# A change to a kernel

A Trainium2 kernel in raw Bass. Each change is traced through the code before it is run; then its result is given, and at the end why.

## The inputs

From the reference program:

~~~python
kernel_name = 'mk_prb_d2_jaxref_r4_7cb4f4'
~~~

The reference program's inputs, by name, type and shape:

~~~text
L0_attn_input_sequence: float32 [2, 2048, 256]
L0_attn_steps_raw: float32 [64]
L0_attn_G_raw: float32 [64]
L0_attn_A_raw: float32 [64]
L0_attn_B_mat: float32 [64, 256, 2]
L0_attn_C_mat: float32 [256, 64, 2]
L0_attn_D_vec: float32 [256]
L0_ffn_weights: float32 [256, 256]
L0_ffn_scale: float32 [256]
L0_ffn_bias: float32 [256]
L1_attn_W_qkv: float32 [256, 768]
L1_attn_b_qkv: float32 [768]
L1_attn_W_out: float32 [256, 256]
L1_attn_b_out: float32 [256]
L1_ffn_ln1_w: float32 [256]
L1_ffn_ln2_w: float32 [256]
L1_ffn_wqkv: float32 [384, 256]
L1_ffn_wo: float32 [256, 256]
L1_ffn_gate_w: float32 [8, 256]
L1_ffn_w13: float32 [8, 1024, 256]
L1_ffn_w2: float32 [8, 256, 512]
~~~

## The kernel

This version passes the check below. Parts that the changes do not touch are left out, as marked.

~~~python
from contextlib import ExitStack
import concourse.bass as bass
from concourse import mybir
ALU = mybir.AluOpType
ACT = mybir.ActivationFunctionType
AX = mybir.AxisListType
F32 = mybir.dt.float32
BF16 = mybir.dt.bfloat16
ds = bass.ds
P = 128
B, L, D = 2, 2048, 256
TOK = B * L
KD = D // P
TPB = 4
BT = TPB * P
NBLK = TOK // BT
# ... lines 17 to 23 left out
HEADS, HD = 16, 16
# ... lines 25 to 27 left out
KV = 4
VW = 32
AUG = 15
# ... lines 31 to 36 left out
NE, FFN = 8, 512
FT = FFN // P
SCALE = HD ** -0.5
class Chain:
    def __init__(self, eng, sem):
        self.eng, self.sem, self.start, self.n = eng, sem, 0, 0
    def did(self, ins):
        ins.then_inc(self.sem, 1)
        self.n += 1
    def settle(self):
        self.eng.wait_ge(self.sem, self.start + self.n)
    def enter(self, i, per):
        self.first, self.per = self.start + self.n, per
        self.start, self.n = i * per + self.first, 0
    def leave(self, times):
        assert self.n == self.per, (self.n, self.per)
        self.start, self.n = self.first + times * self.per, 0
def front(nc, A, M):
    with ExitStack() as ctx:
        def sb(name, shape, dt=F32):
            return ctx.enter_context(nc.sbuf_tensor(name, shape, dt))
        def sem(name):
            return nc.alloc_semaphore(name)
        x_in = [sb(f"f_x{s}", [P, TPB, D]) for s in range(2)]
# ... lines 61 to 65 left out
        rs = sb("f_rs", [P, TPB])
# ... lines 67 to 72 left out
        ident, xnT, f1, f2, pw = M["ident"], M["xnT"], M["f1"], M["f2"], M["pw"]
        s_const, s_const2 = sem("front_consts_loaded"), sem("front_params_loaded")
        s_x = [sem(f"front_x_loaded{s}") for s in range(2)]
# ... lines 76 to 79 left out
        s_dve, s_exp, s_arg, s_tanh, s_cf = (sem("front_dve"), sem("front_exp"), sem("front_tanh_arg"),
                                             sem("front_tanh"), sem("front_coefs"))
        AHEAD = 2 * KD
        x_d = A["x"].rearrange("b (n p) d -> p (b n) d", p=P)
        block = ctx.enter_context(nc.Block())
        @block.sync
        def _(sp):
            for c, name in enumerate(("steps", "G", "A")):
                for half in range(2):
                    sp.dma_start(par[64 * half:64 * half + 64, c:c + 1],
                                 A[name].rearrange("(p a) -> p a", a=1)).then_inc(s_const2, 16)
            with sp.Fori(0, NBLK // 2) as ip:
                for s in range(2):
                    sp.wait_ge(s_xfree, ip * 2 + (s + 1))
                    sp.dma_start(x_in[s][:, :, :], x_d[:, ds((ip * 2 + s) * TPB, TPB), :]).then_inc(s_x[s], 16)
        @block.gpsimd
        def _(pool):
            pool.dma_start(ident[:, :], A["c_ident"]).then_inc(s_const, 16)
            pool.dma_start(b_mat[:, :, :], A["b_mat"].rearrange("(k p) m -> p k m", p=P)).then_inc(s_const, 16)
        C = {n: cf[:, i:i + 1] for i, n in enumerate(
# ... lines 100 to 148 left out
            ch.did(v.tensor_scalar(C["A"], par[:, 2:3], 0.0, None, ALU.max))
# ... lines 150 to 223 left out
        def sb(name, shape, dt=F32):
            return ctx.enter_context(nc.sbuf_tensor(name, shape, dt))
# ... lines 226 to 228 left out
        s_dve = nc.alloc_semaphore("rec_dve")
        block = ctx.enter_context(nc.Block())
# ... lines 231 to 281 left out
def middle(nc, A, M):
    with ExitStack() as ctx:
        def sb(name, shape, dt=F32):
            return ctx.enter_context(nc.sbuf_tensor(name, shape, dt))
        def sem(name):
            return nc.alloc_semaphore(name)
        ps, ident, xnT, y = M["ps"], M["ident"], M["xnT"], M["f2"]
        x_in = [sb(f"m_x{s}", [P, TPB, D]) for s in range(2)]
# ... lines 290 to 296 left out
        hT = sb("m_hT", [P, KD, BT])
        sq = sb("m_sq", [P, TPB, D])
# ... lines 299 to 304 left out
        rs = sb("m_rs", [P, 2, TPB])
# ... lines 306 to 321 left out
        part = [sb(f"m_part{i}", [P, 3, BT], BF16) for i in range(2)]
        s_w = sem("mid_weights_loaded")
        s_wp = sem("mid_weights_prepared")
        s_x = [sem(f"mid_x_loaded{s}") for s in range(2)]
# ... lines 326 to 328 left out
        s_sq, s_h = sem("mid_squares_summed"), sem("mid_h_ready")
        s_xt, s_xT = sem("mid_xn_transposed"), sem("mid_xT_ready")
        s_ht, s_hT = sem("mid_h_transposed"), sem("mid_hT_ready")
# ... lines 332 to 335 left out
        s_st = [sem(f"mid_rows_stored{s}") for s in range(2)]
# ... lines 337 to 339 left out
        s_dve, s_act, s_zero = sem("mid_dve"), sem("mid_act"), sem("mid_zeroed")
# ... lines 341 to 348 left out
        block = ctx.enter_context(nc.Block())
        @block.gpsimd
        def _(pool):
            nc.gpsimd.memset(va[:, :, :, :], 0.0)
            nc.gpsimd.memset(vb[:, :, :, :], 0.0).then_inc(s_zero, 1)
            pool.wait_ge(s_zero, 1)
            nc.gpsimd.memset(va[:, :, :, HD:HD + 1], 1.0)
            nc.gpsimd.memset(vb[:, :, :, HD:HD + 1], 1.0).then_inc(s_zero, 1)
            with pool.Fori(0, NBLK // 2) as ip:
                for s in range(2):
                    blk = ip * 2 + s
                    pool.wait_ge(s_x1, blk + 1)
                    pool.dma_start(x_in[s][:, :, :], x_d[:, ds(blk * TPB, TPB), :]).then_inc(s_x[s], 16)
# ... lines 362 to 475 left out
        def _(act):
# ... lines 477 to 479 left out
            with act.Fori(0, NBLK // 2) as ip:
                for s in range(2):
                    blk = ip * 2 + s
                    for k in range(KD):
                        act.wait_ge(s_f, blk * KD + (k + 1))
                        sc.activation(f[:, k, :], ps[2 + k][:, :], ACT.Identity, bias=cols[:, k, 2:3],
                                      scale=cols[:, k, 1:2]).then_inc(s_fs, 1)
# ... lines 487 to 505 left out
                    for m in range(4):
                        act.wait_ge(s_pr, blk * 13 + (m + 1))
                        act.wait_ge(s_r, blk * NS + (m + 1))
                        sc.activation(xf[(s * NS + m) % 2][:, :], ps[BANK[m]][:, :], ACT.Identity,
                                      bias=(baq[:, m:m + 1] if m < 2 else ba[:, m:m + 1]),
                                      scale=(SCALE if m < 2 else 1.0)).then_inc(s_pa, 1)
                        act.wait_ge(s_pa, blk * 4 + (m + 5))
                        parts(m)
                        if m == 1:
                            for k in range(KD):
                                act.wait_ge(s_ht, blk * KD + (k + 1))
                                sc.activation(hT[:, k, :], ps[2 + k][:, :], ACT.Copy,
                                              scale=cols[:, k, 3:4]).then_inc(s_hT, 1)
# ... lines 519 to 522 left out
        def _(dve):
# ... lines 524 to 535 left out
            with dve.Fori(0, NBLK // 2) as ip:
                b = ip // 2
                ch.enter(ip, 2 * (2 * KD + 2 * TPB + 2 + 3))
                for s in range(2):
# ... lines 540 to 603 left out
                    for m in range(4, NS):
# ... lines 605 to 607 left out
                        sc = SCALE if m < 6 else 1.0
# ... lines 609 to 649 left out
        for at, what in [t for t in todo if t[0] == u]:
# ... lines 651 to 668 left out
    for i, (what, _) in enumerate(out):
# ... lines 670 to 673 left out
def attention(nc, A, M):
    with ExitStack() as ctx:
        def sb(name, shape, dt=F32):
            return ctx.enter_context(nc.sbuf_tensor(name, shape, dt))
        def sem(name):
            return nc.alloc_semaphore(name)
        ps, ident = M["ps"], M["ident"]
# ... lines 681 to 697 left out
        ps_o, ps_t = ps[6], ps[7]
        ps_tb = ps_t.bitcast(BF16)
        turned = ps_t.rearrange("p (j h c) -> p j h c", j=4, h=GH)
        s_c, s_z = sem("att_consts_loaded"), sem("att_zeroed")
# ... lines 702 to 706 left out
        s_sc = sem("att_scored")
        s_ex = sem("att_exp_done")
        s_pv = sem("att_value_product")
        s_oe = sem("att_out_copied")
        s_tt = sem("att_turned")
# ... lines 712 to 718 stand in the diff
        USES = NQB + 1
# ... lines 720 to 722 left out
        def run(eng, step):
# ... lines 724 to 740 left out
        LAST_TURNS = {n: uses_in(WORK)[("turn", n)] for n in range(NQB)}
        block = ctx.enter_context(nc.Block())
        @block.sync
        def _(sp):
            def load(r, i):
# ... lines 746 to 752 left out
                for n in range(NPROD):
                    at = AUG + n * HD
# ... lines 755 to 760 left out
                if second:
                    sp.dma_start(q_op[o][0:AUG, :, :], A["c_qb"]).then_inc(s_q[o], 16)
                    sp.dma_start(k_op[o][0:AUG, 0, :], A["c_kb"]).then_inc(s_q[o], 16)
                    sp.dma_start(v_op[o][:, :, 0:VW],
                                 vb_d[:, ds(b * KT, KT), ds(g * VW, VW)]).then_inc(s_v[o], 16)
                else:
                    sp.dma_start(q_op[o][0:AUG, :, :], A["c_qa"][:, ds(g * GH, GH), :]).then_inc(s_q[o], 16)
                    sp.dma_start(k_op[o][0:AUG, :, :], A["c_ka"][:, ds(g * GH, GH), :]).then_inc(s_q[o], 16)
                    sp.dma_start(v_op[o][:, :, :],
                                 va_d[:, ds(b * KT, KT), ds(g * GH * VW, GH * VW)]).then_inc(s_v[o], 16)
            def rows(r, i, use):
                sp.wait_ge(s_te, use + 2)
                for c in range(3):
                    sp.dma_start(q_op[r % 3][MROW + c:MROW + c + 1, :, :].rearrange("o h (k p) -> o (h k) p", p=P),
                                 mrow[:, c, :]
                                 ).then_inc(s_mr[r % 3], 16)
            for o in range(2):
                sp.sem_inc(s_os[o], 16)
            for dst, src in ((identb, "c_identb"), (mask_q, "c_maskq"), (mask_k, "c_maskk")):
                sp.dma_start(dst[:, :], A[src]).then_inc(s_c, 16)
# ... lines 781 to 783 left out
            def step(r, i):
                t = r + i * 3
                if r + 2 < STEPS:
                    sp.wait_ge(s_pv, before(t, NSC) + NPB)
                    load(r + 2, i)
                tb = t - NGB if r >= NGB else t
                b, g = tb // NG, tb % NG
                ao = M["ao_d"][r // NGB].rearrange("(k p) c -> p k c", p=P)
                for (what, n), use in uses_in(work_of(r)).items():
                    if what == "rows":
                        rows(r + 1, i, uses_before(t) + use)
                    else:
                        sp.wait_ge(s_te, uses_before(t) + (use + 2))
                        sp.dma_start(ao[:, ds(b * KT + n * 4, 4), ds(g * (GH * HD), GH * HD)],
                                     o_row[n % 2][:, :, :]).then_inc(s_os[n % 2], 16)
            run(sp, step)
            for o in range(2):
                sp.wait_ge(s_os[o], STEPS * NQB // 2 * 16 + 16)
# ... lines 802 to 807 stand in the diff
            pe.sem_inc(s_pv, NPB)
            pe.wait_ge(s_c, 48)
            pe.wait_ge(s_z, 1)
# ... lines 811 to 824 left out
            def turn_rows(n_step, use):
                pe.wait_ge(s_mp, n_step + 1)
                pe.wait_ge(s_te, use + 1)
                for c in range(3):
                    ins = pe.transpose(ps_tb[:, c * P:(c + 1) * P], mpart[:, c, :], identb[:, :])
                ins.then_inc(s_tt, 1)
# ... lines 831 to 836 left out
            def step(r, i):
# ... lines 838 to 844 left out
                for what, n in work:
# ... lines 846 to 849 left out
                    elif what == "score":
# ... lines 851 to 853 left out
                        pe.wait_ge(s_ex, before(t, NSC) + (n + 1))
# ... lines 855 to 859 left out
                        ins.then_inc(s_sc, 1)
                    elif what == "value":
# ... lines 862 to 865 left out
                        pe.wait_ge(s_ex, before(t, NSC) + (n + 1 + SCORES_AHEAD))
# ... lines 867 to 878 left out
        def _(act):
            act.sem_inc(s_ex, SCORES_AHEAD)
            act.sem_inc(s_oe, 1)
            def step(r, i):
                t = r + i * 3
                for what, n in work_of(r):
# ... lines 885 to 891 left out
                    elif what == "value" and (n + 1 == NSC or tiles[n + 1][0] != tiles[n][0]):
                        qb = tiles[n][0]
                        act.wait_ge(s_pv, before(t, NSC) + (n + 1 + NPB))
                        at = (uses_before(t) + LAST_TURNS[qb - 2] if qb >= 2
                              else uses_before(t) - USES + LAST_TURNS[qb + 2])
                        act.wait_ge(s_tt, at + (1 + TURNS_AHEAD))
                        nc.scalar.activation(o_sb[qb % 2][:, :], ps_o[:, :], ACT.Copy).then_inc(s_oe, 1)
            run(act, step)
        @block.vector
        def _(dve):
            v = nc.vector
            ch = Chain(dve, s_dve)
            dve.sem_inc(s_md, MAXES_AHEAD)
            dve.sem_inc(s_te, 1)
            dve.wait_ge(s_z, 1)
# ... lines 907 to 912 left out
            def rows(t, use, link, settle):
# ... lines 914 to 926 left out
                v.tensor_tensor(mpart[:, 2, 0:n], mrest[:, :], mpart[:, 1, 0:n], ALU.subtract).then_inc(s_mp, 1)
# ... lines 928 to 935 left out
            def step(r, i):
# ... lines 937 to 954 left out
            for r0 in (0, NGB):
# ... lines 956 to 961 left out
                step(r0 + 7, 0)
def after(nc, A, M):
    with ExitStack() as ctx:
        def sb(name, shape, dt=F32):
# ... lines 966 to 973 stand in the diff
        aoT = [sb(f"p_aoT{a}", [P, KD, BT]) for a in range(2)]
        w = [sb(f"p_w{a}", [P, KD, D]) for a in range(2)]
# ... lines 976 to 991 stand in the diff
        s_pj, s_xp = sem("post_projected"), sem("post_residual_ready")
        s_sq, s_ms, s_sd = sem("post_squares_summed"), sem("post_mean_square"), sem("post_rms_ready")
# ... lines 994 to 1000 stand in the diff
        block = ctx.enter_context(nc.Block())
        @block.sync
        def _(sp):
# ... lines 1004 to 1014 stand in the diff
                    sp.wait_ge(s_xp, blk + 1)
                    for tile, d in zip((ao[0][s], ao[1][s], x1[s], xn[s]), rows):
                        sp.dma_start(tile[:, :, :], d[:, ds(blk * TPB, TPB), :]).then_inc(s_in[s], 16)
# ... lines 1018 to 1026 stand in the diff
                    blk = ip * 2 + s
                    pe.wait_ge(s_in[s], ip * 64 + 64)
# ... lines 1029 to 1042 left out
                    pe.wait_ge(s_h, blk + 1)
                    for k in range(KD):
                        for j in range(TPB):
                            ins = pe.transpose(ps[k][:, j * P:(j + 1) * P], h2[:, j, k * P:(k + 1) * P], ident[:, :])
# ... lines 1047 to 1053 stand in the diff
                    for j in range(TPB):
                        ins = pe.transpose(ps[3][:, j * P:(j + 1) * P], lgT[:, j * P:(j + 1) * P], ident[:, :])
                    ins.then_inc(s_lx, 1)
                    pe.wait_ge(s_lg, blk + 1)
# ... lines 1058 to 1064 stand in the diff
                    for a in range(2):
                        for k in range(KD):
                            act.wait_ge(s_at, blk * 4 + (2 * a + k + 1))
                            sc.activation(aoT[a][:, k, :], ps[2 * a + k][:, :], ACT.Copy).then_inc(s_aoT, 1)
                    act.wait_ge(s_xp, blk + 3)
                    for j in range(TPB):
                        ins = sc.activation(sq[:, j, :], xp[:, j, :], ACT.Square, accum_out=ms[:, j:j + 1])
                    ins.then_inc(s_sq, 1)
                    act.wait_ge(s_ms, blk + 1)
# ... lines 1074 to 1091 stand in the diff
                    blk = ip * 2 + s
                    dve.wait_ge(s_in[s], ip * 64 + 64)
# ... lines 1094 to 1107 left out
                    v.tensor_tensor(res[:, ds(blk * TPB, TPB), :], r[:, :, :], xp[:, :, :], ALU.add).then_inc(s_xp, 1)
                    dve.wait_ge(s_sq, blk + 1)
                    v.tensor_scalar(msv[:, :], ms[:, :], 1.0 / D, LN_EPS, ALU.mult, ALU.add).then_inc(s_ms, 1)
# ... lines 1111 to 1131 stand in the diff
            step(v.tensor_tensor(pr[:, :, :], ex[:, :, :], wide(rsm), ALU.mult))
            ranks = rank[:, :].unsqueeze(1).to_broadcast([P, NT, NE])
            def first_of_largest(m, one, p):
                step(v.tensor_reduce(m[:, :], p[:, :, :], AX.X, ALU.max))
                step(v.tensor_tensor(eq[:, :, :], p[:, :, :], wide(m), ALU.is_equal))
# ... lines 1137 to 1247 stand in the diff
            return nc.dram_tensor(name, shape, dt).ap()
        M = {"x1_d": dram("x1_rows", (TOK, D)), "xn_d": dram("xn_rows", (TOK, D)),
# ... lines 1250 to 1255 stand in the diff
        M["ident"] = ctx.enter_context(nc.sbuf_tensor("ident", [P, P], F32))
        with ExitStack() as first:
            def sb(name, shape, dt=F32):
                return first.enter_context(nc.sbuf_tensor(name, shape, dt))
# ... lines 1260 to 1266 left out
        if stage == 1:
            s_o = nc.alloc_semaphore("dbg")
            with nc.Block() as block:
                @block.sync
                def _(sp):
                    sp.dma_start(out, M["x1_d"]).then_inc(s_o, 16)
                    sp.wait_ge(s_o, 16)
            return
        attention(nc, A, M)
        if stage == 2:
            s_o = nc.alloc_semaphore("dbg")
            with nc.Block() as block:
                @block.sync
                def _(sp):
                    sp.dma_start(out[0:2048], M["ao_d"][0][2048:]).then_inc(s_o, 16)
# ... lines 1282 to 1297 stand in the diff
    inv = (1.0 / 10000.0 ** (np.arange(0, HD, 2, dtype=np.float32) / np.float32(HD))).astype(np.float32)
    ang = (np.arange(L, dtype=np.float32)[:, None] * inv[None, :]).astype(np.float32)
    emb = np.concatenate([ang, ang], axis=1).T
    sign = np.where(np.arange(HD) < HD // 2, -1.0, 1.0).astype(np.float32)[:, None]
# ... lines 1302 to 1307 left out
    pos = np.arange(L)
# ... lines 1309 to 1322 left out
def kernel(**inputs):
# ... lines 1324 to 1345 left out
    feed, A = {}, {}
    for name, a in arrays.items():
        a = _np.ascontiguousarray(a)
        feed[f"in_{name}"] = a
        A[name] = nc.dram_tensor(f"in_{name}", a.shape, _mybir.dt.from_np(a.dtype), kind="ExternalInput").ap()
# ... lines 1351 to 1354 left out
~~~

## The check

Each version is built for the chip and then run in the instruction-level simulator with its race detector on. The run must end, and the outputs must be finite and agree with the reference within bounds. A version can fail by a data race, a semaphore race, a deadlock, NaN or inf, wrong values, a read of memory that it has not written, or a refusal by the build. The simulator fills memory that was never written with NaN and refuses most reads of bytes that still belong to an earlier tile.

## Change 1, to the kernel above

~~~diff
--- before.py
+++ after.py
@@ -712,7 +712,8 @@
         s_te = sem("att_turned_taken")
         s_mp = sem("att_max_parts_ready")
         s_os = [sem(f"att_rows_stored{i}") for i in range(2)]
-        s_dve = sem("att_dve")
+        s_dve, s_zs = sem("att_dve"), sem("att_zeros_stored")
+        zeros = sb("a_zeros", [P, 4, D])
         MAXES_AHEAD, SCORES_AHEAD, TURNS_AHEAD = 2, 2, NQB + 1
         tiles, maxes = score_tiles(), max_tiles()
         NSC, NMX = len(tiles), len(maxes)
@@ -802,6 +803,12 @@
         @block.gpsimd
         def _(pool):
             nc.gpsimd.memset(mpart[:, :, :], 0.0).then_inc(s_z, 1)
+            nc.gpsimd.memset(zeros[:, :, :], 0.0).then_inc(s_z, 1)
+            pool.wait_ge(s_z, 2)
+            hs = M["hs_d"].rearrange("(n p) d -> p n d", p=P)
+            for n in range(0, NTILES, 4):
+                pool.dma_start(hs[:, n:n + 4, :], zeros[:, :, :]).then_inc(s_zs, 16)
+            pool.wait_ge(s_zs, NTILES // 4 * 16)
         @block.tensor
         def _(pe):
             pe.sem_inc(s_tt, TURNS_AHEAD)
@@ -966,8 +973,7 @@
             return ctx.enter_context(nc.sbuf_tensor(name, shape, dt))
         def sem(name):
             return nc.alloc_semaphore(name)
-        ps, ident, res, h2T, wts = M["ps"], M["ident"], M["res"], M["h2T"], M["wts"]
-        NT = TOK // P
+        ps, ident, res, h2r, lg = M["ps"], M["ident"], M["res"], M["h2_rows"], M["logits"]
         ao = [[sb(f"p_ao{a}{s}", [P, TPB, D]) for s in range(2)] for a in range(2)]
         x1 = [sb(f"p_x1{s}", [P, TPB, D]) for s in range(2)]
         xn = [sb(f"p_xn{s}", [P, TPB, D]) for s in range(2)]
@@ -976,16 +982,13 @@
         bo = sb("p_bo", [P, D])
         xp = sb("p_xp", [P, TPB, D])
         r = sb("p_r", [P, TPB, D])
-        sq = sb("p_sq", [P, TPB, D])
+        sq = sb("p_sq", [P, TPB, D], BF16)
         h2 = sb("p_h2", [P, TPB, D])
+        h2T = sb("p_h2T", [P, KD, BT])
         ms, msv, sd, rs = (sb(f"p_{n}", [P, TPB]) for n in ("ms", "msv", "sd", "rs"))
-        ln2 = sb("p_ln2", [P, KD])
+        ln2 = sb("p_ln2", [P, D])
         gate = sb("p_gate", [P, KD, NE])
         lgT = sb("p_lgT", [P, BT])
-        lg = sb("p_lg", [P, NT, NE])
-        rank = sb("p_rank", [P, NE])
-        ex, pr, eq, one1, one2, p2 = (sb(f"p_{n}", [P, NT, NE]) for n in ("ex", "pr", "eq", "one1", "one2", "p2"))
-        m1, m2, rk, sm, rsm = (sb(f"p_{n}", [P, NT]) for n in ("m1", "m2", "rk", "sm", "rsm"))
         s_w, s_z = sem("post_weights_loaded"), sem("post_zeroed")
         s_in = [sem(f"post_rows_loaded{s}") for s in range(2)]
         s_at, s_aoT = sem("post_attention_turned"), sem("post_aoT_ready")
@@ -994,7 +997,7 @@
         s_h, s_ht, s_hT = sem("post_h_ready"), sem("post_h_turned"), sem("post_hT_ready")
         s_lt, s_lc, s_lx, s_lg = (sem("post_logits_transposed"), sem("post_logits_copied"),
                                   sem("post_logits_turned"), sem("post_logits_ready"))
-        s_arg, s_ex = sem("post_exp_argument"), sem("post_exp")
+        s_hk = sem("post_h_kept")
         s_dve = sem("post_dve")
         rows = [M["ao_d"][0], M["ao_d"][1], M["x1_d"], M["xn_d"]]
         rows = [d.rearrange("(n p) d -> p n d", p=P) for d in rows]
@@ -1004,11 +1007,10 @@
             for dst, src in ((w[0][:, :, :], A["w_out"].rearrange("(k p) m -> p k m", p=P)),
                              (w[1][:, :, :], A["wo"].rearrange("(k p) m -> p k m", p=P)),
                              (gate[:, :, :], A["gate"].rearrange("(k p) m -> p k m", p=P)),
-                             (ln2[:, :], A["ln2"].rearrange("(k p) -> p k", p=P)),
-                             (bo[:, :], A["b_out"].partition_broadcast(P)),
-                             (rank[:, :], A["c_rank"])):
-                with nc.allow_non_contiguous_dma(reason="a vector, one feature per partition"):
-                    sp.dma_start(dst, src).then_inc(s_w, 16)
+                             (ln2[:, :], A["ln2"].partition_broadcast(P)),
+                             (bo[:, :], A["b_out"].partition_broadcast(P))):
+                sp.dma_start(dst, src).then_inc(s_w, 16)
+            sp.dma_start(M["w13"][:, :, :], A["w13"].rearrange("e (k p) m -> p (e k) m", p=P)).then_inc(M["s_w13"], 16)
             with sp.Fori(0, NBLK // 2) as ip:
                 for s in range(2):
                     blk = ip * 2 + s
@@ -1018,9 +1020,13 @@
         @block.gpsimd
         def _(pool):
             nc.gpsimd.memset(lgT[:, :], 0.0).then_inc(s_z, 1)
+            pool.sem_inc(s_hk, 1)
+            with pool.Fori(0, NBLK) as blk:
+                pool.wait_ge(s_h, blk + 1)
+                nc.gpsimd.tensor_copy(h2r[:, ds(blk * TPB, TPB), :], h2[:, :, :]).then_inc(s_hk, 1)
         @block.tensor
         def _(pe):
-            pe.wait_ge(s_w, 96)
+            pe.wait_ge(s_w, 80)
             pe.wait_ge(s_z, 1)
             with pe.Fori(0, NBLK // 2) as ip:
                 for s in range(2):
@@ -1047,7 +1053,7 @@
                         ins.then_inc(s_ht, 1)
                     pe.wait_ge(s_hT, blk * KD + KD)
                     for k in range(KD):
-                        ins = pe.matmul(ps[2][0:NE, :], gate[:, k, :], h2T[:, k, ds(blk * BT, BT)],
+                        ins = pe.matmul(ps[2][0:NE, :], gate[:, k, :], h2T[:, k, :],
                                         start=(k == 0), stop=(k == KD - 1))
                     ins.then_inc(s_lt, 1)
                     pe.wait_ge(s_lc, blk + 1)
@@ -1058,7 +1064,7 @@
         @block.scalar
         def _(act):
             sc = nc.scalar
-            act.wait_ge(s_w, 96)
+            act.wait_ge(s_w, 80)
             with act.Fori(0, NBLK // 2) as ip:
                 for s in range(2):
                     blk = ip * 2 + s
@@ -1074,18 +1080,15 @@
                     sc.activation(sd[:, :], msv[:, :], ACT.Sqrt).then_inc(s_sd, 1)
                     for k in range(KD):
                         act.wait_ge(s_ht, blk * KD + (k + 1))
-                        sc.activation(h2T[:, k, ds(blk * BT, BT)], ps[k][:, :], ACT.Copy,
-                                      scale=ln2[:, k:k + 1]).then_inc(s_hT, 1)
+                        sc.activation(h2T[:, k, :], ps[k][:, :], ACT.Copy).then_inc(s_hT, 1)
                     act.wait_ge(s_lt, blk + 1)
                     sc.activation(lgT[0:NE, :], ps[2][0:NE, :], ACT.Copy).then_inc(s_lc, 1)
-            act.wait_ge(s_arg, 1)
-            sc.activation(ex[:, :, :], ex[:, :, :], ACT.Exp).then_inc(s_ex, 1)
         @block.vector
         def _(dve):
             v = nc.vector
             ch = Chain(dve, s_dve)
             dve.sem_inc(s_xp, 2)
-            dve.wait_ge(s_w, 96)
+            dve.wait_ge(s_w, 80)
             with dve.Fori(0, NBLK // 2) as ip:
                 ch.enter(ip, 2 * 6)
                 for s in range(2):
@@ -1111,21 +1114,88 @@
                     dve.wait_ge(s_sd, blk + 1)
                     ch.did(v.reciprocal(rs[:, :], sd[:, :]))
                     ch.settle()
+                    dve.wait_ge(s_hk, blk + 1)
                     for j in range(TPB):
-                        ins = v.tensor_scalar(h2[:, j, :], xp[:, j, :], rs[:, j:j + 1], None, ALU.mult)
+                        ins = v.scalar_tensor_tensor(h2[:, j, :], xp[:, j, :], rs[:, j:j + 1], ln2[:, :],
+                                                     ALU.mult, ALU.mult)
                     ins.then_inc(s_h, 1)
                     dve.wait_ge(s_lx, blk + 1)
                     v.tensor_copy(lg[:, ds(blk * TPB, TPB), :],
                                   ps[3].rearrange("p (j e) -> p j e", j=TPB)[:, :, 0:NE]).then_inc(s_lg, 1)
             ch.leave(NBLK // 2)
-            dve.wait_ge(s_lg, NBLK)
+TR = P
+NTILES = TOK * 2 // TR + NE
+PER = TOK // TR
+def route(nc, A, M):
+    with ExitStack() as ctx:
+        def sb(name, shape, dt=F32):
+            return ctx.enter_context(nc.sbuf_tensor(name, shape, dt))
+        def sem(name):
+            return nc.alloc_semaphore(name)
+        ps, lg, h2r, pos, wt = M["ps"], M["logits"], M["h2_rows"], M["pos"], M["wt"]
+        NT = TOK // P
+        rank = sb("r_rank", [P, NE])
+        steps = sb("r_steps", [P, NE, PER])
+        tiles = sb("r_tiles", [P, NTILES])
+        upper = sb("r_upper", [P, P])
+        ones = sb("r_ones", [P, NE * NT])
+        ex, pr, eq, p2 = (sb(f"r_{n}", [P, NT, NE]) for n in ("ex", "pr", "eq", "p2"))
+        one = [sb(f"r_one{n}", [P, NT, NE]) for n in range(2)]
+        m = [sb(f"r_m{n}", [P, NT]) for n in range(2)]
+        rk, sm, rsm = (sb(f"r_{n}", [P, NT]) for n in ("rk", "sm", "rsm"))
+        sel = sb("r_sel", [P, NE, NT])
+        cum = sb("r_cum", [P, NE, NT])
+        tot, base, full, need, end, count = (sb(f"r_{n}", [P, NE]) for n in
+                                             ("tot", "base", "full", "need", "end", "count"))
+        more = sb("r_more", [P, NE, PER])
+        at = sb("r_at", [P, NTILES, NE])
+        et = sb("r_et", [P, NTILES])
+        posf = [sb(f"r_posf{n}", [P, NT]) for n in range(2)]
+        s_w = sem("route_consts_loaded")
+        s_arg, s_ex = sem("route_exp_argument"), sem("route_exp")
+        s_tot, s_cnt = sem("route_totals_ready"), sem("route_counts_ready")
+        s_pos, s_sc = sem("route_places_ready"), sem("route_rows_scattered")
+        s_one, s_dve = sem("route_ones"), sem("route_dve")
+        block = ctx.enter_context(nc.Block())
+        @block.sync
+        def _(sp):
+            for dst, src in ((rank[:, :], "c_rank"), (steps[:, :, :], "c_steps"), (tiles[:, :], "c_tiles"),
+                             (upper[:, :], "c_upper")):
+                sp.dma_start(dst, A[src]).then_inc(s_w, 16)
+            sp.dma_start(M["w2"][:, :, :], A["w2"].rearrange("e (k p) m -> p (e k) m", p=P)).then_inc(M["s_w2"], 16)
+        @block.scalar
+        def _(act):
+            act.wait_ge(s_arg, 1)
+            nc.scalar.activation(ex[:, :, :], ex[:, :, :], ACT.Exp).then_inc(s_ex, 1)
+        @block.tensor
+        def _(pe):
+            pe.wait_ge(s_w, 64)
+            pe.wait_ge(s_one, 1)
+            pe.wait_ge(s_tot, 1)
+            pe.matmul(ps[0][:, 0:NE], upper[:, :], tot[:, :], start=True, stop=True).then_inc(s_cnt, 1)
+            pe.matmul(ps[1][:, 0:NE], ones[:, 0:P], tot[:, :], start=True, stop=True).then_inc(s_cnt, 1)
+        @block.gpsimd
+        def _(pool):
+            nc.gpsimd.memset(ones[:, :], 1.0).then_inc(s_one, 1)
+            pool.wait_ge(s_pos, 1)
+            for n in range(NT):
+                for c in range(2):
+                    pool.indirect_dma_start(
+                        out=M["hs_d"], out_offset=bass.IndirectOffsetOnAxis(ap=pos[c][:, n:n + 1], axis=0),
+                        in_=h2r[:, n, :], in_offset=None).then_inc(s_sc, 16)
+            pool.wait_ge(s_sc, NT * 2 * 16)
+        @block.vector
+        def _(dve):
+            v = nc.vector
+            ch = Chain(dve, s_dve)
             def wide(t):
                 return t[:, :].unsqueeze(2).to_broadcast([P, NT, NE])
             def step(ins):
                 ch.did(ins)
                 ch.settle()
-            step(v.tensor_reduce(m1[:, :], lg[:, :, :], AX.X, ALU.max))
-            v.tensor_tensor(ex[:, :, :], lg[:, :, :], wide(m1), ALU.subtract).then_inc(s_arg, 1)
+            dve.wait_ge(s_w, 64)
+            step(v.tensor_reduce(m[0][:, :], lg[:, :, :], AX.X, ALU.max))
+            v.tensor_tensor(ex[:, :, :], lg[:, :, :], wide(m[0]), ALU.subtract).then_inc(s_arg, 1)
             dve.wait_ge(s_ex, 1)
             step(v.tensor_reduce(sm[:, :], ex[:, :, :], AX.X, ALU.add))
             step(v.reciprocal(rsm[:, :], sm[:, :]))
@@ -1137,111 +1207,244 @@
                 step(v.tensor_tensor(eq[:, :, :], eq[:, :, :], ranks, ALU.mult))
                 step(v.tensor_reduce(rk[:, :], eq[:, :, :], AX.X, ALU.max))
                 step(v.tensor_tensor(one[:, :, :], eq[:, :, :], wide(rk), ALU.is_equal))
-            first_of_largest(m1, one1, pr)
-            step(v.scalar_tensor_tensor(p2[:, :, :], one1[:, :, :], -2.0, pr[:, :, :], ALU.mult, ALU.add))
-            first_of_largest(m2, one2, p2)
-            step(v.tensor_tensor(sm[:, :], m1[:, :], m2[:, :], ALU.add))
+            first_of_largest(m[0], one[0], pr)
+            step(v.scalar_tensor_tensor(p2[:, :, :], one[0][:, :, :], -2.0, pr[:, :, :], ALU.mult, ALU.add))
+            first_of_largest(m[1], one[1], p2)
+            step(v.tensor_tensor(sm[:, :], m[0][:, :], m[1][:, :], ALU.add))
             step(v.reciprocal(rsm[:, :], sm[:, :]))
-            step(v.tensor_tensor(eq[:, :, :], one1[:, :, :], one2[:, :, :], ALU.add))
-            step(v.tensor_tensor(eq[:, :, :], eq[:, :, :], pr[:, :, :], ALU.mult))
-            step(v.tensor_tensor(wts[:, :, :], eq[:, :, :], wide(rsm), ALU.mult))
+            for c in range(2):
+                step(v.tensor_tensor(wt[c][:, :], m[c][:, :], rsm[:, :], ALU.mult))
+            dve.wait_ge(s_one, 1)
+            step(v.tensor_tensor(sel[:, :, :].rearrange("p e n -> p n e"), one[0][:, :, :], one[1][:, :, :], ALU.add))
+            step(v.tensor_tensor_scan(cum[:, :, :].rearrange("p e n -> p (e n)"), ones[:, :],
+                                      sel[:, :, :].rearrange("p e n -> p (e n)"), 0.0, ALU.mult, ALU.add))
+            step(v.tensor_copy(tot[:, 0:1], cum[:, 0:1, NT - 1]))
+            v.tensor_tensor(tot[:, 1:], cum[:, 1:, NT - 1], cum[:, 0:NE - 1, NT - 1], ALU.subtract).then_inc(s_tot, 1)
+            dve.wait_ge(s_cnt, 2)
+            step(v.tensor_copy(count[:, :], ps[1][:, 0:NE]))
+            step(v.tensor_tensor(more[:, :, :], count[:, :].unsqueeze(2).to_broadcast([P, NE, PER]), steps[:, :, :],
+                                 ALU.is_gt))
+            step(v.tensor_reduce(need[:, :], more[:, :, :], AX.X, ALU.add))
+            step(v.tensor_tensor_scan(end[:, :], ones[:, 0:NE], need[:, :], 0.0, ALU.mult, ALU.add))
+            step(v.tensor_tensor(full[:, :], end[:, :], need[:, :], ALU.subtract))
+            step(v.scalar_tensor_tensor(base[:, :], full[:, :], float(TR), ps[0][:, 0:NE], ALU.mult, ALU.add))
+            step(v.tensor_scalar(base[:, :], base[:, :], -1.0, None, ALU.add))
+            step(v.tensor_tensor(base[:, 1:], base[:, 1:], cum[:, 0:NE - 1, NT - 1], ALU.subtract))
+            step(v.tensor_tensor(cum[:, :, :], cum[:, :, :], base[:, :].unsqueeze(2).to_broadcast([P, NE, NT]),
+                                 ALU.add))
+            for c in range(2):
+                step(v.tensor_tensor(eq[:, :, :], one[c][:, :, :], cum[:, :, :].rearrange("p e n -> p n e"), ALU.mult))
+                step(v.tensor_reduce(posf[c][:, :], eq[:, :, :], AX.X, ALU.add))
+                step(v.tensor_copy(pos[c][:, :], posf[c][:, :]))
+            dve.sem_inc(s_pos, 1)
+            step(v.tensor_tensor(at[:, :, :], tiles[:, :].unsqueeze(2).to_broadcast([P, NTILES, NE]),
+                                 end[:, :].unsqueeze(1).to_broadcast([P, NTILES, NE]), ALU.is_ge))
+            step(v.tensor_reduce(et[:, :], at[:, :, :], AX.X, ALU.add))
+            step(v.tensor_scalar(et[:, :], et[:, :], float(NE - 1), None, ALU.min))
+            step(v.tensor_copy(M["tile_expert"][:, :], et[:, :]))
 def experts(nc, A, M, out):
     with ExitStack() as ctx:
         def sb(name, shape, dt=F32):
             return ctx.enter_context(nc.sbuf_tensor(name, shape, dt))
         def sem(name):
             return nc.alloc_semaphore(name)
-        ps, res, h2T, wts = M["ps"], M["res"], M["h2T"], M["wts"]
-        w13 = [sb(f"e_w13{s}", [P, KD, 2 * FFN]) for s in range(2)]
-        w2 = [sb(f"e_w2{s}", [P, FT, D]) for s in range(2)]
-        act_out = [sb(f"e_silu{i}", [P, BT]) for i in range(2)]
-        g = [sb(f"e_g{s}", [P, FT, BT]) for s in range(2)]
-        s_w = [sem(f"exp_weights_loaded{s}") for s in range(2)]
-        s_up, s_si = sem("exp_up_ready"), sem("exp_silu_ready")
-        s_gp = sem("exp_product_ready")
-        s_dn = sem("exp_down_ready")
-        s_acc = sem("exp_added")
-        s_out = sem("exp_stored")
-        DOWN_AHEAD = (NBLK + 2) * TPB
-        out_v = out.rearrange("(n p) d -> p n d", p=P)
+        ps, ident, w13, w2 = M["ps"], M["ident"], M["w13"], M["w2"]
+        x_in = [sb(f"e_x{s}", [P, D]) for s in range(2)]
+        hT = [sb(f"e_hT{s}", [P, KD, P]) for s in range(2)]
+        si = [sb(f"e_silu{s}", [P, FFN]) for s in range(2)]
+        g = [sb(f"e_g{s}", [P, FFN]) for s in range(2)]
+        gT = [sb(f"e_gT{s}", [P, FT, P]) for s in range(2)]
+        y = [sb(f"e_y{s}", [P, D]) for s in range(2)]
+        ps_g, ps_u, ps_t = ps[0:2], ps[2:4], ps[4:6]
+        ps_h, ps_y = ps[6], ps[7]
+        s_x = [sem(f"exp_rows_loaded{s}") for s in range(2)]
+        s_ht, s_hT = sem("exp_rows_turned"), sem("exp_hT_ready")
+        s_up, s_si, s_g = sem("exp_up_ready"), sem("exp_silu_ready"), sem("exp_product_ready")
+        s_gt, s_gT = sem("exp_product_turned"), sem("exp_gT_ready")
+        s_dn, s_y = sem("exp_down_ready"), sem("exp_result_copied")
+        s_st = [sem(f"exp_results_stored{s}") for s in range(2)]
+        AHEAD = 2
+        hs_d = M["hs_d"].rearrange("(n p) d -> p n d", p=P)
+        ys_d = M["ys_d"].rearrange("(n p) d -> p n d", p=P)
         block = ctx.enter_context(nc.Block())
         @block.sync
         def _(sp):
-            with sp.Fori(0, NE // 2) as ep:
-                for es in range(2):
-                    sp.wait_ge(s_dn, (ep * 2 + es) * (NBLK * TPB) + (DOWN_AHEAD - NBLK * TPB))
-                    e = ds(ep * 2 + es, 1)
-                    sp.dma_start(w13[es][:, :, :], A["w13"][e, :, :].rearrange("o (k p) m -> p (o k) m", p=P)
-                                 ).then_inc(s_w[es], 16)
-                    sp.dma_start(w2[es][:, :, :], A["w2"][e, :, :].rearrange("o (k p) m -> p (o k) m", p=P)
-                                 ).then_inc(s_w[es], 16)
-            for blk in range(NBLK):
-                sp.wait_ge(s_acc, ((NE - 1) * NBLK + blk + 1) * TPB + TPB)
-                sp.dma_start(out_v[:, blk * TPB:(blk + 1) * TPB, :],
-                             res[:, blk * TPB:(blk + 1) * TPB, :]).then_inc(s_out, 16)
-            sp.wait_ge(s_out, NBLK * 16)
+            for s in range(2):
+                sp.sem_inc(s_st[s], 16)
+            def load(n, s):
+                sp.wait_ge(s_ht, n + 1)
+                sp.dma_start(x_in[s][:, :], hs_d[:, ds(n, 1), :].rearrange("p o d -> p (o d)")).then_inc(s_x[s], 16)
+            def store(n, s):
+                sp.wait_ge(s_y, n + (1 + AHEAD))
+                sp.dma_start(ys_d[:, ds(n, 1), :].rearrange("p o d -> p (o d)"), y[s][:, :]).then_inc(s_st[s], 16)
+            load(0, 0)
+            load(1, 1)
+            with sp.Fori(0, NTILES // 2 - 1) as i:
+                for s in range(2):
+                    load(i * 2 + (s + 2), s)
+                    store(i * 2 + s, s)
+            for s in range(2):
+                store(NTILES - 2 + s, s)
+            for s in range(2):
+                sp.wait_ge(s_st[s], NTILES // 2 * 16 + 16)
         @block.tensor
         def _(pe):
-            pe.sem_inc(s_dn, DOWN_AHEAD)
-            with pe.Fori(0, NE // 2) as ep:
-                for es in range(2):
-                    with pe.Fori(0, NBLK // 2) as ip:
-                        pe.wait_ge(s_w[es], ep * 32 + 32)
-                        for s in range(2):
-                            n = ep * (2 * NBLK) + ip * 2 + (es * NBLK + s)
-                            for f in range(FT):
-                                pe.wait_ge(s_gp, n * FT + (f + 1))
-                                for part in range(2):
-                                    at = part * FFN + f * P
-                                    for k in range(KD):
-                                        ins = pe.matmul(ps[2 * (f % 2) + part], w13[es][:, k, at:at + P],
-                                                        h2T[:, k, ds((ip * 2 + s) * BT, BT)],
-                                                        start=(k == 0), stop=(k == KD - 1))
-                                ins.then_inc(s_up, 1)
-                        for s in range(2):
-                            n = ep * (2 * NBLK) + ip * 2 + (es * NBLK + s)
-                            pe.wait_ge(s_gp, n * FT + (FT + 2))
-                            for j in range(TPB):
-                                pe.wait_ge(s_acc, n * TPB + (j + 1))
-                                for f in range(FT):
-                                    ins = pe.matmul(ps[4 + j][:, 0:D], g[s][:, f, j * P:(j + 1) * P],
-                                                    w2[es][:, f, :], start=(f == 0), stop=(f == FT - 1))
-                                ins.then_inc(s_dn, 1)
+            pe.sem_inc(s_ht, AHEAD)
+            pe.sem_inc(s_gt, AHEAD)
+            pe.sem_inc(s_dn, AHEAD)
+            pe.wait_ge(M["s_w13"], 16)
+            pe.wait_ge(M["s_w2"], 16)
+            def expert(n):
+                return pe.value_load(M["tile_expert"][0:1, ds(n, 1)], min_val=0, max_val=NE - 1)
+            def turn_rows(i, n, s):
+                pe.wait_ge(s_x[s], i * 16 + 16)
+                pe.wait_ge(s_hT, n + (AHEAD - 1))
+                for k in range(KD):
+                    ins = pe.transpose(ps_h[:, s * D + k * P:s * D + (k + 1) * P], x_in[s][:, k * P:(k + 1) * P],
+                                       ident[:, :])
+                ins.then_inc(s_ht, 1)
+            def up(n, s):
+                e = expert(n)
+                pe.wait_ge(s_hT, n + (1 + AHEAD))
+                pe.wait_ge(s_g, n + 1)
+                for part, bank in enumerate((ps_g[s], ps_u[s])):
+                    for k in range(KD):
+                        ins = pe.matmul(bank[:, :], hT[s][:, k, :],
+                                        w13[:, ds(e * KD + k, 1), part * FFN:(part + 1) * FFN].rearrange(
+                                            "p o m -> p (o m)"), start=(k == 0), stop=(k == KD - 1))
+                ins.then_inc(s_up, 1)
+            def turn_products(n, s):
+                pe.wait_ge(s_g, n + (1 + AHEAD))
+                pe.wait_ge(s_gT, n + 1)
+                for f in range(FT):
+                    ins = pe.transpose(ps_t[s][:, f * P:(f + 1) * P], g[s][:, f * P:(f + 1) * P], ident[:, :])
+                ins.then_inc(s_gt, 1)
+            def down(n, s):
+                e = expert(n)
+                pe.wait_ge(s_gT, n + (1 + AHEAD))
+                pe.wait_ge(s_y, n + (AHEAD - 1))
+                for f in range(FT):
+                    ins = pe.matmul(ps_y[:, s * D:(s + 1) * D], gT[s][:, f, :],
+                                    w2[:, ds(e * FT + f, 1), :].rearrange("p o m -> p (o m)"),
+                                    start=(f == 0), stop=(f == FT - 1))
+                ins.then_inc(s_dn, 1)
+            turn_rows(0, 0, 0)
+            up(0, 0)
+            turn_rows(0, 1, 1)
+            up(1, 1)
+            turn_rows(1, 2, 0)
+            turn_products(0, 0)
+            with pe.Fori(0, NTILES // 2 - 2) as i:
+                for s in range(2):
+                    n = i * 2 + (s + 2)
+                    up(n, s)
+                    turn_rows(i + (1 + s), n + 1, 1 - s)
+                    turn_products(n - 1, 1 - s)
+                    down(n - 2, s)
+            n = NTILES - 2
+            up(n, 0)
+            turn_rows(NTILES // 2 - 1, n + 1, 1)
+            turn_products(n - 1, 1)
+            down(n - 2, 0)
+            up(n + 1, 1)
+            turn_products(n, 0)
+            down(n - 1, 1)
+            turn_products(n + 1, 1)
+            down(n, 0)
+            down(n + 1, 1)
         @block.scalar
         def _(act):
-            with act.Fori(0, NE // 2) as ep:
-                for es in range(2):
-                    with act.Fori(0, NBLK // 2) as ip:
-                        for s in range(2):
-                            n = ep * (2 * NBLK) + ip * 2 + (es * NBLK + s)
-                            for f in range(FT):
-                                act.wait_ge(s_up, n * FT + (f + 1))
-                                act.wait_ge(s_gp, n * FT + (f + 1))
-                                nc.scalar.activation(act_out[f % 2][:, :], ps[2 * (f % 2)], ACT.Silu
-                                                     ).then_inc(s_si, 1)
+            act.sem_inc(s_hT, AHEAD)
+            act.sem_inc(s_gT, AHEAD)
+            def rows(n, s):
+                act.wait_ge(s_ht, n + (1 + AHEAD))
+                act.wait_ge(s_up, n + 1)
+                nc.scalar.activation(hT[s][:, :, :].rearrange("p k t -> p (k t)"), ps_h[:, s * D:(s + 1) * D],
+                                     ACT.Copy).then_inc(s_hT, 1)
+            def silu(n, s):
+                act.wait_ge(s_up, n + (1 + AHEAD))
+                act.wait_ge(s_g, n + 1)
+                nc.scalar.activation(si[s][:, :], ps_g[s][:, :], ACT.Silu).then_inc(s_si, 1)
+            def products(n, s):
+                act.wait_ge(s_gt, n + (1 + AHEAD))
+                act.wait_ge(s_dn, n + 1)
+                nc.scalar.activation(gT[s][:, :, :].rearrange("p f t -> p (f t)"), ps_t[s][:, :],
+                                     ACT.Copy).then_inc(s_gT, 1)
+            rows(0, 0)
+            rows(1, 1)
+            silu(0, 0)
+            with act.Fori(0, NTILES // 2 - 1) as i:
+                for s in range(2):
+                    n = i * 2 + (s + 2)
+                    rows(n, s)
+                    silu(n - 1, 1 - s)
+                    products(n - 2, s)
+            n = NTILES
+            silu(n - 1, 1)
+            products(n - 2, 0)
+            products(n - 1, 1)
         @block.vector
         def _(dve):
             v = nc.vector
-            dve.sem_inc(s_gp, 2)
-            dve.sem_inc(s_acc, TPB)
-            with dve.Fori(0, NE // 2) as ep:
-                for es in range(2):
-                    with dve.Fori(0, NBLK // 2) as ip:
-                        for s in range(2):
-                            n = ep * (2 * NBLK) + ip * 2 + (es * NBLK + s)
-                            dve.wait_ge(s_dn, n * TPB + (DOWN_AHEAD - TPB))
-                            for f in range(FT):
-                                dve.wait_ge(s_si, n * FT + (f + 1))
-                                v.tensor_tensor(g[s][:, f, :], act_out[f % 2][:, :], ps[2 * (f % 2) + 1],
-                                                ALU.mult).then_inc(s_gp, 1)
-                        for s in range(2):
-                            n = ep * (2 * NBLK) + ip * 2 + (es * NBLK + s)
-                            for j in range(TPB):
-                                dve.wait_ge(s_dn, n * TPB + (j + 1 + DOWN_AHEAD))
-                                tile = ds((ip * 2 + s) * TPB + j, 1)
-                                v.scalar_tensor_tensor(res[:, tile, :], ps[4 + j][:, 0:D].unsqueeze(1),
-                                                       wts[:, tile, ds(ep * 2 + es, 1)].rearrange("p a b -> p (a b)"),
-                                                       res[:, tile, :], ALU.mult, ALU.add).then_inc(s_acc, 1)
+            dve.sem_inc(s_up, AHEAD)
+            dve.sem_inc(s_g, AHEAD)
+            dve.sem_inc(s_y, AHEAD)
+            def product(n, s):
+                dve.wait_ge(s_si, n + 1)
+                dve.wait_ge(s_gt, n + 1)
+                v.tensor_tensor(g[s][:, :], si[s][:, :], ps_u[s][:, :], ALU.mult).then_inc(s_g, 1)
+            def result(i, n, s):
+                dve.wait_ge(s_dn, n + (1 + AHEAD))
+                dve.wait_ge(s_st[s], i * 16 + 16)
+                v.tensor_copy(y[s][:, :], ps_y[:, s * D:(s + 1) * D]).then_inc(s_y, 1)
+            product(0, 0)
+            product(1, 1)
+            with dve.Fori(0, NTILES // 2 - 1) as i:
+                for s in range(2):
+                    n = i * 2 + (s + 2)
+                    product(n, s)
+                    result(i, n - 2, s)
+            for s in range(2):
+                result(NTILES // 2 - 1, NTILES - 2 + s, s)
+def combine(nc, A, M, out):
+    with ExitStack() as ctx:
+        def sem(name):
+            return nc.alloc_semaphore(name)
+        NT, R = TOK // P, 4
+        res, pos, wt = M["res"], M["pos"], M["wt"]
+        y = [[ctx.enter_context(nc.sbuf_tensor(f"c_y{c}{i}", [P, D], F32)) for i in range(R)] for c in range(2)]
+        s_g = [[sem(f"comb_gathered{c}{i}") for i in range(R)] for c in range(2)]
+        s_a, s_b, s_out = sem("comb_first_added"), sem("comb_second_added"), sem("comb_stored")
+        out_v = out.rearrange("(n p) d -> p n d", p=P)
+        block = ctx.enter_context(nc.Block())
+        @block.gpsimd
+        def _(pool):
+            for n in range(NT):
+                if n >= R:
+                    pool.wait_ge(s_b, n - R + 1)
+                for c in range(2):
+                    pool.indirect_dma_start(
+                        out=y[c][n % R][:, :], out_offset=None, in_=M["ys_d"],
+                        in_offset=bass.IndirectOffsetOnAxis(ap=pos[c][:, n:n + 1], axis=0)
+                    ).then_inc(s_g[c][n % R], 16)
+        @block.vector
+        def _(dve):
+            v = nc.vector
+            for n in range(NT):
+                dve.wait_ge(s_g[0][n % R], (n // R + 1) * 16)
+                v.scalar_tensor_tensor(res[:, n, :], y[0][n % R][:, :], wt[0][:, n:n + 1], res[:, n, :],
+                                       ALU.mult, ALU.add).then_inc(s_a, 1)
+                dve.wait_ge(s_g[1][n % R], (n // R + 1) * 16)
+                dve.wait_ge(s_a, n + 1)
+                v.scalar_tensor_tensor(res[:, n, :], y[1][n % R][:, :], wt[1][:, n:n + 1], res[:, n, :],
+                                       ALU.mult, ALU.add).then_inc(s_b, 1)
+        @block.sync
+        def _(sp):
+            for b in range(NBLK):
+                sp.wait_ge(s_b, (b + 1) * TPB)
+                sp.dma_start(out_v[:, b * TPB:(b + 1) * TPB, :],
+                             res[:, b * TPB:(b + 1) * TPB, :]).then_inc(s_out, 16)
+            sp.wait_ge(s_out, NBLK * 16)
 def program(nc, A, out, stage):
     with ExitStack() as ctx:
         def dram(name, shape, dt=F32):
@@ -1250,6 +1453,7 @@
              "qa_d": dram("qa_parts", (3, B * D, L), BF16), "ka_d": dram("ka_parts", (3, B * D, L), BF16),
              "qb_d": dram("qb_parts", (3, B * D, L), BF16), "kb_d": dram("kb_parts", (3, B * KV * HD, L), BF16),
              "va_d": dram("va_tiles", (TOK, HEADS * VW)), "vb_d": dram("vb_tiles", (TOK, KV * VW)),
+             "hs_d": dram("expert_rows", (NTILES * TR, D)), "ys_d": dram("expert_results", (NTILES * TR, D)),
              "ao_d": [dram(f"attention{i}_rows", (TOK, D)) for i in range(2)]}
         M["banks"] = ctx.enter_context(nc.psum_tensor("banks", [P, 8, 512], F32))
         M["ps"] = [M["banks"][:, i, :] for i in range(8)]
@@ -1282,16 +1486,31 @@
                     sp.dma_start(out[2048:], M["ao_d"][1][2048:]).then_inc(s_o, 16)
                     sp.wait_ge(s_o, 32)
             return
-        M["res"] = ctx.enter_context(nc.sbuf_tensor("res", [P, TOK // P, D], F32))
-        M["h2T"] = ctx.enter_context(nc.sbuf_tensor("h2T", [P, KD, TOK], F32))
-        M["wts"] = ctx.enter_context(nc.sbuf_tensor("wts", [P, TOK // P, NE], F32))
-        after(nc, A, M)
-        experts(nc, A, M, out)
+        def keep(name, shape, dt=F32):
+            return ctx.enter_context(nc.sbuf_tensor(name, shape, dt))
+        NT = TOK // P
+        M["res"] = keep("res", [P, NT, D])
+        M["logits"] = keep("logits", [P, NT, NE])
+        M["pos"] = [keep(f"place{c}", [P, NT], mybir.dt.uint32) for c in range(2)]
+        M["wt"] = [keep(f"weight{c}", [P, NT]) for c in range(2)]
+        M["tile_expert"] = keep("tile_expert", [P, NTILES], mybir.dt.int32)
+        M["w13"] = keep("w13", [P, NE * KD, 2 * FFN])
+        M["s_w13"], M["s_w2"] = nc.alloc_semaphore("w13_loaded"), nc.alloc_semaphore("w2_loaded")
+        with ExitStack() as rows:
+            M["h2_rows"] = rows.enter_context(nc.sbuf_tensor("h2_rows", [P, NT, D], F32))
+            after(nc, A, M)
+            M["w2"] = rows.enter_context(nc.sbuf_tensor("w2", [P, NE * FT, D], F32))
+            route(nc, A, M)
+            experts(nc, A, M, out)
+        combine(nc, A, M, out)
 def constants():
     import numpy as np
     bf = np.dtype("bfloat16")
     c = {"c_ident": np.eye(P, dtype=np.float32), "c_identb": np.eye(P, dtype=np.float32).astype(bf)}
     c["c_rank"] = np.tile(np.arange(NE, 0, -1, dtype=np.float32), (P, 1))
+    c["c_steps"] = np.tile(np.arange(PER, dtype=np.float32) * TR, (P, NE, 1))
+    c["c_tiles"] = np.tile(np.arange(NTILES, dtype=np.float32), (P, 1))
+    c["c_upper"] = np.triu(np.ones((P, P), np.float32), 1)
     q, k = np.arange(P)[:, None], np.arange(P)[None, :]
     c["c_maskq"] = np.where(k > q, MASKED, 0.0).astype(np.float32).astype(bf)
     c["c_maskk"] = np.ascontiguousarray(c["c_maskq"].T)
~~~

### Trace

1. Hunks in order.
 - attention: adds `s_zs`, tile `a_zeros` (4 KiB per partition) and a second `s_z` increment. Pool stores zeros to `hs_d`.
 - after: drops `res`-side names `h2T`/`wts`. `sq` becomes BF16, `h2T` becomes a local [P,KD,BT], and `ln2` becomes [P,D]. The `s_w` count goes from 96 to 80. Adds `s_hk`, a Pool copy to `h2r`, and the `w13` load on `M["s_w13"]`. The Exp moves out.
 - route: new block with softmax, top two, places, scatter to `hs_d`, `w2` load, `tile_expert`.
 - experts: rewritten per 128-row tile, with all eight PSUM banks and new semaphores.
 - combine: new gathers from `ys_d`, adds into `res`, stores.
 - program and constants: persistent tiles, DRAM tensors, three constants.

2. Attention. NTILES = 4096*2/128 + 8 = 72. The loop makes 18 stores, and `pool.wait_ge(s_zs, NTILES // 4 * 16)` asks for 288 = 18*16. `pool.wait_ge(s_z, 2)` precedes the stores. Can `pe.wait_ge(s_z, 1)` be met by the wrong memset? The `mpart` memset comes first on the same queue and completes first, so 1 still means `mpart`.

3. Space in after, its largest point. `res` 32 KiB, `logits` 1, `w13` 16*1024*4 = 64, `h2_rows` 32, `ident` 0.5, small ones under 1, so about 130.3. The local tiles are `ao` 16, `x1` 8, `xn` 8, `aoT` 8, `w` 4, `bo` 1, `xp`/`r` 8, `sq` 2, `h2` 4, `h2T` 4, `ln2` 1, `lgT` 2, so about 66. The sum is near 196.4 KiB; the Trainium skill's SBUF page gives about 208 usable. Route (with `w2` 32) and experts (about 180) are smaller.

4. After, semaphores. Five loads on `s_w` make 80, and all three waits say 80. `w13` goes to its own semaphore. Is `h2` overwritten under Pool's copy? `s_hk` starts at 1, so block 0 passes `dve.wait_ge(s_hk, blk + 1)`; block 1 needs 2, the copy of block 0; block 7 needs 8. PE's reads of `h2` are covered by the previous `s_lx` wait. Single-buffered `h2T`: ACT rewrites it after the next `s_ht`, whose transposes follow the old matmuls on PE. That closes too.

5. `sq` in BF16: the accumulator output `ms` stays F32. `ln2` is now applied inside `scalar_tensor_tensor`, before the transposes, which is the same product.

6. Route arithmetic. `cum` is one running sum over (e n), and `tot` takes differences. `upper` is strictly upper, so matmul row m gets the sum over p < m. `count` is at most 4096, and `steps` 0..31*128 gives ceil(count/128). `base` = full*128 + prefix - 1 - previous cum, and the base update is settled before `cum` changes. Places are then unique and below 9216. `s_one`, `s_tot` and `s_cnt` (2) each have their increments, and `s_pos` is raised after a settle. Scatters total 64*16, as waited for.

7. Experts, initial counts. SP raises `s_st` by 16 each. PE raises `s_ht`, `s_gt` and `s_dn` by 2; ACT raises `s_hT` and `s_gT` by 2; DVE raises `s_up`, `s_g` and `s_y` by 2. Does DVE's increment of `s_up` mix with PE's? `rows(0)` waits for `s_up` >= 1. PE's `up(0)` waits for `s_hT` >= 3, which needs `rows(0)`, so DVE's increment always precedes PE's. No race there.

8. Experts, PE prologue. `turn_rows(0,0,0)` needs `s_x[0]` >= 16 from load(0), whose wait `s_ht` >= 1 is met at the start. `up(0,0)` needs `s_hT` >= 3 and `s_g` >= 1. `turn_rows(0,1,1)` needs `s_x[1]` >= 16 and `s_hT` >= 2. `up(1,1)` follows. `turn_rows(1,2,0)` needs `s_x[0]` >= 32, which is load(2). SP issues it first in its loop once `s_ht` >= 3, met by turn_rows(0). `turn_products(0,0)` needs `s_g` >= 3; DVE's `product(0,0)` supplies it after `silu(0)`. All of these go through.

9. Experts, first PE loop trip, i=0, s=0, n=2. The order is `up(2,0)`, `turn_rows(i + (1 + s), n + 1, 1 - s)` = turn_rows(1, 3, 1), `turn_products(1, 1)`, `down(0, 0)`. `up(2,0)` needs `s_hT` >= 5, that is `rows(2,0)`; ACT reaches it with `s_ht` >= 5 (turn_rows(2)) and `s_up` >= 3. It passes. turn_rows(1,3,1) then runs `pe.wait_ge(s_x[s], i * 16 + 16)` = `s_x[1]` >= 32. Only load(1) has raised `s_x[1]`, to 16, so load(3,1) must have been issued.

10. When does SP issue load(3,1)? Its loop body is `load(i * 2 + (s + 2), s)` then `store(i * 2 + s, s)`. For i=0 that is load(2,0), store(0,0), load(3,1), store(1,1), so store(0,0) stands in front of load(3,1). It runs `sp.wait_ge(s_y, n + (1 + AHEAD))` = `s_y` >= 3. DVE's initial increment gives 2, and the third comes from `result(0, 0, 0)`. That runs `dve.wait_ge(s_dn, n + (1 + AHEAD))` = `s_dn` >= 3. PE's initial increment gives 2, and the third is `down(0, 0)`.

11. Is there another issuer of `down(0)` or of load(3)? `down(0,0)` stands only at the end of PE's first s=0 body, behind turn_rows(1,3,1); the prologue has no down. load(3) exists only in SP's loop, since the prologue loads 0 and 1. The cycle is: PE waits for load(3), SP waits in store(0) for `result(0)`, DVE waits for `down(0)`, and `down(0)` sits behind PE's wait. Each sequencer runs its waits in program order, so no timing or data breaks it.

12. The rest of experts. A store and DVE's `s_st` waits match: 36 stores per slot, final 36*16+16. The PE loop covers n = 2..69, and the tail covers 70 and 71. Combine: slots of four are reused after `s_b` >= n-3, and `s_a` orders the two adds. These counts are sound but are not reached.

13. Weighing. Attention, after and route trace through cleanly. The `value_load` and one-element `rearrange` forms are a small build risk that no printed line decides. The experts block stops on every schedule at tile 3, with PE at `s_x[1]` >= 32, SP at `s_y` >= 3, DVE and ACT starved behind them. The forecast is a deadlock.

Verdict before the run: it deadlocks (chance of passing: 4 in 100).

### Result

The version deadlocked.

~~~text
DeadlockException: Deadlock detected!
simulate(): machine quiescent with 5 timeline(s) still parked — deadlock:
  Core 0: DVE waits for ACT, ACT waits for PE, PE waits for SP, SP waits for DVE.
  The program has branches, so an instruction said to be still to come may never run.
  Core 0: DVE is stuck at I-28861 (EventSemaphore, just before kernel.py:1395): exp_silu_ready (Sem216) is 2 and must be >= 3. ACT I-28812 (Activation, kernel.py:1367) adds 1 on each pass of its loop, and ACT is stuck in that loop at I-28821; 2 more instructions would add to it.
  Core 0: ACT is stuck at I-28821 (EventSemaphore, just before kernel.py:1362): exp_rows_turned (Sem213) is 5 and must be >= 6. PE I-28305 (Matmult, kernel.py:1303) would add 1, but comes 2 instructions after I-28302, where PE is stuck; 2 more instructions would add to it.
  Core 0: PE is stuck at I-28302 (RegisterAlu, just before kernel.py:1303): exp_rows_loaded1 (Sem212) is 16 and must be >= 32. SP I-28106 (DMACopy, kernel.py:1276) would add 16, but comes 4 instructions after I-29567, where SP is stuck.
  Core 0: SP is stuck at I-29567 (FusedRegOps, just before kernel.py:1279): exp_result_copied (Sem221) is 2 and must be >= 3. DVE I-28869 (TensorCopy, kernel.py:1399) would add 1, but comes 3 instructions after I-28861, where DVE is stuck; 3 more instructions would add to it.
  ... the rest is left out
~~~

## Trying a fix

Step 11 found the SP-PE knot: exp_rows_loaded1 stays 16, short of 32. DVE is parked earlier than it said, in product(2,0) with exp_silu_ready 2, because ACT's rows(3,1) precedes silu(2,0). Reordering down alone therefore fails; load(n + 3) must precede store(n).

~~~diff
--- before.py
+++ after.py
@@ -1280,10 +1280,12 @@
             load(0, 0)
             load(1, 1)
-            with sp.Fori(0, NTILES // 2 - 1) as i:
-                for s in range(2):
-                    load(i * 2 + (s + 2), s)
+            load(2, 0)
+            with sp.Fori(0, NTILES // 2 - 2) as i:
+                for s in range(2):
+                    load(i * 2 + (s + 3), 1 - s)
                     store(i * 2 + s, s)
-            for s in range(2):
-                store(NTILES - 2 + s, s)
+            load(NTILES - 1, 1)
+            for n in range(NTILES - 4, NTILES):
+                store(n, n % 2)
             for s in range(2):
                 sp.wait_ge(s_st[s], NTILES // 2 * 16 + 16)
@@ -1323,5 +1325,5 @@
                 e = expert(n)
                 pe.wait_ge(s_gT, n + (1 + AHEAD))
-                pe.wait_ge(s_y, n + (AHEAD - 1))
+                pe.wait_ge(s_y, n + AHEAD)
                 for f in range(FT):
                     ins = pe.matmul(ps_y[:, s * D:(s + 1) * D], gT[s][:, f, :],
~~~

Loads cover 0 to 71 and stores 0 to 71, 36 per slot. load(n + 3) needs only turn_rows(n + 1), which precedes down(n). The second edit keeps down(n) off PSUM bank 7 until result(n - 1) has read it; that result needs nothing behind down(n), so no new cycle forms. Values from routing, experts and combine were never compared, which is the main remaining risk. Chance of passing: 84 in 100.

The patched version passed the check.

The pass confirms that the pipeline now ends with values in bounds; it was not run on a chip. The patch cures the fault and keeps the change. The wait `n + AHEAD` rules out an overlap of `down(n)` with `result(n - 1)`, and no run tested that hunk alone. "needs only turn_rows(n + 1)" is false inside the loop: `load(n + 3)` also stands behind `store(n - 1)`, so it needs `down(n - 1)`, which is safe.

## Why change 1 failed

Each sequencer passes its own waits in program order, a rule that comes from the code's queues. A load that a result's producers need must therefore not stand behind that result's store. Before the change, SP issued the expert weight loads in one loop and stored `res` only after it, so no store stood in front of a load. The same waits would hang a chip, since nothing in the cycle depends on timing or data.

The bank fault has its own rule: by the Trainium skill (PSUM page), TensorE writing a bank while VectorE reads it in the same quadrant is a collision, even at disjoint columns. The read of the other half must be covered by a wait that the writer's queue has passed, be it the writer's own or an earlier one. `turn_rows(n + 1)` is covered in the second way: `up(n)` in front of it has waited for `rows(n)`.

The trace in hindsight. The forecast of a deadlock was right. Steps 9 and 10 hold, and so does the part of step 11 that finds `load(3, 1)` behind `store(0, 0)`.

Step 11, "DVE waits for `down(0)`", is false: DVE never gets there. It is stuck in `product(2, 0)`, behind ACT's `rows(3, 1)`, so ACT is a link of the cycle.

Step 12, "These counts are sound", passes over a second fault. In the failing version `down(n)` waits for `s_y` >= n + 1, which `result(n - 2)` supplies. For the last two, `down(70)` and `down(71)` in the tail, no earlier wait on PE's queue covers `result(n - 1)` either, so by these waits DVE can still read the other half of bank `ps_y` while PE writes. The patched version waits for `n + AHEAD`, so it lacks this. Neither run settles the bank question: the first stopped before any `down`, and the second already had the stricter wait.

The build doubt of step 13 is settled: the version was built, since the simulator that reported the deadlock runs after the build.

To carry over. When a software pipeline puts loads and stores on one in-order queue, follow each store back to its producer, through every engine in between, and check that no load this producer chain needs stands behind the store. When two halves of one PSUM bank serve as double buffers on the same partitions, check that a wait passed on the writer's queue, its own or an earlier one, covers the other engine's read of the other half.
